# A change to a kernel

A Trainium2 kernel in raw Bass. Each change is traced through the code before it is run; then its result is given, and at the end why.

## The inputs

From the reference program:

~~~python
kernel_name = 'mk_flamingo_gated_d2_seqx_r8_46d15c'
~~~

The reference program's inputs, by name, type and shape:

~~~text
x: float32 [2, 256, 128]
ctx_1024: float32 [2, 512, 128]
mask_1x1xSxS2_bk0: bool [1, 1, 256, 512]
mask_BxSxS2_bk1: bool [2, 256, 512]
g_xattn: float32 [2]
g_ffn: float32 [2]
L0_xattn_Wq: float32 [128, 128]
L0_xattn_bq: float32 [128]
L0_xattn_Wk: float32 [128, 128]
L0_xattn_bk: float32 [128]
L0_xattn_Wv: float32 [128, 128]
L0_xattn_bv: float32 [128]
L0_xattn_Wo: float32 [128, 128]
L0_xattn_bo: float32 [128]
L0_ffn_weight: float32 [128, 128]
L1_xattn_W_Q: float32 [1024, 128]
L1_xattn_b_Q: float32 [1024]
L1_xattn_W_K: float32 [1024, 128]
L1_xattn_b_K: float32 [1024]
L1_xattn_W_V: float32 [1024, 128]
L1_xattn_b_V: float32 [1024]
L1_xattn_W_out: float32 [128, 1024]
L1_xattn_b_out: float32 [128]
L1_ffn_Wg: float32 [128, 32]
L1_ffn_W1: float32 [32, 128, 64]
L1_ffn_W2: float32 [32, 64, 128]
L1_ffn_W3: float32 [32, 128, 64]
L1_ffn_Ws1: float32 [128, 128]
L1_ffn_Ws2: float32 [128, 128]
L1_ffn_Ws3: float32 [128, 128]
~~~

## The kernel

This version passes the check below. Parts that the changes do not touch are left out, as marked.

~~~python
import concourse.bass as bass
from concourse import mybir
from contextlib import ExitStack
F32 = mybir.dt.float32
F32R = mybir.dt.float32r
BF16 = mybir.dt.bfloat16
U8 = mybir.dt.uint8
ALU = mybir.AluOpType
ACT = mybir.ActivationFunctionType
X = mybir.AxisListType.X
P = 128
B, SQ, SK = 2, 256, 512
# ... lines 13 to 15 left out
NQ = SQ // P
NK = SK // P
LN_EPS = 1e-5
COL, NCOLS = {}, 0
for _name, _n in (("bq0", 1), ("bk0", 1), ("bq00", 1), ("bk00", 1), ("bq1", 8), ("bk1", 8), ("gates", 4), ("lo_k", 1), ("lo_q", 1),
                  ("neg_half", 4), ("bv0", 1), ("bv1", 8)):
    COL[_name], NCOLS = slice(NCOLS, NCOLS + _n), NCOLS + _n
FAR = 1.7e38
# ... lines 24 to 27 left out
LEAD = 6
NS, NP, NCOL = 3, 6, 8
NV = 4
NV1 = 3
NKQ = 3
class Block:
    def __init__(self, m, layer, b, g, first):
        self.m, self.layer, self.b, self.g, self.first = m, layer, b, g, first
        self.heads, self.width, self.depth = ((4, 32, 8), (2, 64, 64))[layer]
        self.groups = (4, 8)[layer]
        self.units = self.heads * NQ
        self.end = first + self.units
# ... lines 40 to 44 left out
def make_blocks():
    blocks, first = [], 0
    for layer in range(2):
        for b in range(B):
            for g in range((4, 8)[layer]):
                blocks.append(Block(len(blocks), layer, b, g, first))
                first = blocks[-1].end
    return blocks
BLOCKS = make_blocks()
TOTAL = BLOCKS[-1].end
L1_AT = BLOCKS[8].first
# ... lines 56 to 80 stand in the diff
    for b in range(B):
        for o, job in ((1, ("turn_x", b)), (3, ("rotate", b)), (7, ("turn_xq", b)), (9, ("ffn", b)),
                       (12, ("ln", 2, b))):
            plan.setdefault(Y_DONE[0, b] + o, []).append(job)
    after = {}
# ... lines 86 to 109 left out
RING = 3
LAG = 3
# ... lines 112 to 119 stand in the diff
EXPERT_PIECES = (slice(0, 6), slice(6, 12), slice(12, HALVES))
PIECES_FROM = 14
# ... lines 122 to 128 left out
def unit(u):
    k = [k for k in BLOCKS if k.first <= u < k.end][0]
    return (k, *divmod(u - k.first, NQ))
def build(nc, a, out):
    ctx = ExitStack()
    with ctx:
        def sb(name, shape, dt=F32):
            return ctx.enter_context(nc.sbuf_tensor(name, shape, dt))
        def sem(name):
            return ctx.enter_context(nc.semaphore(name))
        bank = [ctx.enter_context(nc.psum_tensor(f"bank{i}", [P, 512], F32)) for i in range(8)]
        score_bank = bank[0:2]
        turn_bank = bank[2:4]
# ... lines 142 to 144 left out
        ident = sb("ident", [P, P])
        had = sb("had", [P, P])
        cols = sb("cols", [P, NCOLS])
        lo_k, lo_q = cols[:, COL["lo_k"]], cols[:, COL["lo_q"]]
        gates = cols[:, COL["gates"]]
        bq00, bk00 = cols[:, COL["bq00"]], cols[:, COL["bk00"]]
        bq0, bk0, bv0, bq1, bk1, bv1 = (cols[:, COL[n]] for n in ("bq0", "bk0", "bv0", "bq1", "bk1", "bv1"))
# ... lines 152 to 161 left out
        veps = sb("veps", [P, NT])
        rstd = sb("rstd", [P, NT])
# ... lines 164 to 169 stand in the diff
        probsT = sb("probsT", [P, 2, 4, NK, SQ])
# ... lines 171 to 176 stand in the diff
        w0T = shared[:, 256:768].rearrange("p (i c) -> p i c", i=4)
        mask0 = shared[:, 768:1280].bitcast(BF16).rearrange("p (t k) -> p t k", t=NQ)
        ctxT = shared[:, 1280:2304]
        v_flat = shared[:, 2304:2816].rearrange("p (k c) -> p k c", k=NK)
        we3 = shared[:, 0:HALVES * P].rearrange("p (e c) -> p e c", e=HALVES)
        parts = sb("parts", [P, 6144], F32R)
        q0 = parts[:, 0:4096].rearrange("p (g h q) -> p g h q", g=4, h=4)
        k0 = parts[:, 4096:6144].rearrange("p (g k) -> p g k", g=4)
# ... lines 185 to 187 left out
        bo0 = sb("bo0", [P, P])
# ... lines 189 to 195 left out
        bo1 = sb("bo1", [P, P])
        mask1 = sb("mask1", [P, B, NQ, SK], BF16)
        k1_high = sb("k1_high", [P, NKQ, SK], F32R)
        k1_low = sb("k1_low", [P, 2, SK], F32R)
# ... lines 200 to 212 stand in the diff
        qs = sb("qs", [P, 3, NQ])
        gateT = [xqT[0:EXPERTS, :], xq[0:EXPERTS, :, :].rearrange("p t c -> p (t c)")]
# ... lines 215 to 220 stand in the diff
        lr = sb("lr", [P, NQ])
        top8 = fs[:, 1, 0:16].rearrange("p (t c) -> p t c", t=NQ)
        room = fs[:, 1, 24:26]
        sel_b = fs[:, 1, 32:96].bitcast(BF16).rearrange("p (t e) -> p t e", t=NT)
# ... lines 225 to 245 left out
        def expert_step(low, which, d):
            if d < QUADS:
                return homes[3 * d + which][:, 256 * low:256 * low + 256]
            c = 256 * (which % 2) + 128 * low
            return homes[3 * d + which // 2][:, c:c + 128]
        def expert_part(low, which, p):
# ... lines 252 to 261 stand in the diff
        var_ready = sem("var_ready")
# ... lines 263 to 266 left out
        scored = sem("scored")
        maxed = sem("maxed")
        exped = sem("exped")
# ... lines 270 to 275 stand in the diff
        mix_half = sem("mix_half")
# ... lines 277 to 283 left out
        k_staged = [sem("k_staged0"), sem("k_staged1")]
        q_staged = [sem("q_staged0"), sem("q_staged1")]
# ... lines 286 to 326 left out
            return job_free[PLACE[job][0]], PLACE[job][1] + 1
# ... lines 328 to 333 stand in the diff
            sp.dma_start(x_sb[:, 0:NQ, :], a["x"][:, 0:NQ, :]).then_inc(ld["x0"], 16)
            sp.dma_start(ctxT[:, 0:SK], a["ctxT"][:, 0:SK]).then_inc(ld["ctx0"], 16)
# ... lines 336 to 341 stand in the diff
            sp.dma_start(bo0[:, :], a["L0_xattn_bo"].partition_broadcast(P)).then_inc(ld["bo0"], 16)
# ... lines 343 to 375 stand in the diff
            sp.dma_start(m1_u8[:, :, :, :], a["mask1"]).then_inc(ld["m1"], 16)
            sp.dma_start(w1_flat[:, :], a["w1"]).then_inc(ld["w1"], 16)
            sp.dma_start(w1_out[:, :, :], a["w1_out"]).then_inc(ld["bo1"], 16)
# ... lines 379 to 400 stand in the diff
                    sp.dma_start(q1_both[own[1 - h], s, h, :].bitcast(F32),
                                 q1_split[own[h], i, 1, :].bitcast(F32)).then_inc(q_stacked[s], 16)
            for t in sorted(PLAN):
                for j in PLAN[t]:
                    if j[0] in ("k", "q") and BLOCKS[j[1]].layer == 1:
# ... lines 406 to 437 left out
        def _(pool):
            late = [0]
            def publish_late(ins):
                late[0] += 1
                ins.then_inc(late_ready, 1)
                pool.wait_ge(late_ready, late[0])
            def rstd_of(n, b):
                pool.wait_ge(var_ready, LN[n, b] + 1)
                ts = ln_tiles(n, b)
                cols = slice(ts[0], ts[-1] + 1)
                pool.tensor_tensor(rstd[:, cols], veps[:, cols], neg_half[:, cols], ALU.pow).then_inc(rstd_ready, 1)
                if (n, b) in BY_POOL:
                    pool.wait_ge(rstd_ready, LN[n, b] + 1)
                    for i in ts:
                        pool.tensor_scalar(xn[:, i, :], x_sb[:, i, :], mv[:, i, 0:1], rstd[:, i:i + 1],
# ... lines 453 to 459 stand in the diff
                splits[0] += 1
                pool.tensor_scalar(high, full, 1.0, 1.0, ALU.mult, ALU.mult).then_inc(split_step, 1)
                pool.wait_ge(split_step, splits[0])
                pool.tensor_tensor(low, full, high.bitcast(F32), ALU.subtract).then_inc(ready, 1)
            def split_part(what, n):
# ... lines 465 to 468 left out
                    split(ctx_high[:, c], ctx_low[:, c], ctxT[:, c], ctx_split)
# ... lines 470 to 482 stand in the diff
                    for m in (22, 23):
                        pool.wait_ge((k_stacked if n < 14 else q_stacked)[m % NKQ], 64 * turns_of_stack(m))
# ... lines 485 to 488 left out
            def low_hid(e):
                if e >= 2 * STEPS - 2:
                    return
                cols = 2 * SQ if e % STEPS < QUADS else SQ
# ... lines 493 to 495 left out
                pool.tensor_tensor(hid_low[:, e % RING, 0:cols], hidT[:, e % RING, 0:cols], hid_high[:, e % RING, 0:cols].bitcast(F32),
                                   ALU.subtract).then_inc(low_hid_ready, 1)
# ... lines 498 to 509 stand in the diff
                if b:
                    pool.wait_ge(mixed, g + 1)
                pool.wait_ge(*freed(("v0", b)))
                slots, own = [x[:, :, :].rearrange("p k (h j c) -> p k h j c", h=4, j=4) for x in (val[:, g, :, :], v_flat)]
                pool.tensor_scalar(slots[:, :, :, 2 * (g % 2), :], own[:, :, :, g, :], 1.0, 1.0, ALU.mult, ALU.mult).then_inc(val_ready, 1)
            def scale_bias(layer):
                pool.wait_ge(tanh_ready, 1)
                pool.wait_ge(*((ld["bo1"], 32) if layer else (ld["bo0"], 16)))
                bo = (bo0, bo1)[layer]
                pool.tensor_scalar(bo[:, :], bo[:, :], tanh_g[:, layer:layer + 1], 1.0, ALU.mult, ALU.mult).then_inc(bias_scaled, 1)
            def add_bias(layer, b):
# ... lines 521 to 523 left out
                pool.tensor_tensor(x, x, (bo0, bo1)[layer][:, :].unsqueeze(1).to_broadcast([P, NQ, P]), ALU.add).then_inc(biased, 1)
            for t in range(-LEAD, TOTAL):
# ... lines 526 to 531 stand in the diff
                for b in range(B):
# ... lines 533 to 576 left out
        def _(act):
            act.dma_start(cols[:, :], a["cols"]).then_inc(ld["cols"], 16)
# ... lines 579 to 599 stand in the diff
                               turn_bank[u % 2][:, :].rearrange("p (k q) -> p k q", q=P),
                               ACT.Copy).then_inc(copied[u % 2], 1)
            def mix_copy(k):
                n = mixes(k)
                act.wait_ge(mixed, k.m + 1)
# ... lines 605 to 609 left out
            def job(j):
# ... lines 611 to 615 left out
                if name in ("k", "q"):
                    k = BLOCKS[j[1]]
                    cols = SK if name == "k" else SQ
                    i, row = k.m % 2, slice(k.g, k.g + 1)
                    if k.layer == 0:
                        high, sign, bias = ((high_q, lo_q, minus_bq0), (high_k, lo_k, minus_bk0))[name == "k"]
                        act.wait_ge(minus_ready, 2)
                        act.activation(high, job_bank[:, 0:cols], ACT.Identity, bias=bias[:, 0:1],
                                       scale=sign[:, 0:1]).then_inc(high_ready, 1)
# ... lines 625 to 631 stand in the diff
                            act.wait_ge(q_staged[k.m - 8], 32)
                        else:
                            act.wait_ge(q_stacked[(k.m - 2) % NKQ], 64 * turns_of_stack(k.m - 2))
                        high = q1_split[:, i, 0, :]
                    act.activation(high, job_bank[:, 0:cols], ACT.Identity, bias=bias[:, row]).then_inc(high_ready, 1)
                elif name == "kn":
                    act.activation(k1_high[:, j[1], :], job_bank[:, :], ACT.Identity, bias=bk0[:, 0:1]).then_inc(high_ready, 1)
# ... lines 639 to 668 left out
            act.wait_ge(ld["cols"], 16)
# ... lines 670 to 672 left out
            def attend(t):
                for k in BLOCKS:
                    if t == k.copy_at and (k.layer or k.g == 3):
# ... lines 676 to 684 stand in the diff
                if t == EXPERTS_AT - 1:
                    act.activation(warm[:, :], warm[:, :], ACT.Silu)
            def high_hid(e):
                cols = 2 * SQ if e % STEPS < QUADS else SQ
# ... lines 689 to 691 left out
                act.activation(hid_high[:, e % RING, 0:cols], hidT[:, e % RING, 0:cols], ACT.Copy).then_inc(high_hid_ready, 1)
# ... lines 693 to 717 left out
        def _(dve):
            steps = [0]
            def step(ins):
                steps[0] += 1
                ins.then_inc(dve_step, 1)
                dve.wait_ge(dve_step, steps[0])
# ... lines 724 to 728 left out
            def ln_stats(n, b):
# ... lines 730 to 732 left out
                cols = slice(ts[0], ts[-1] + 1)
# ... lines 734 to 739 left out
            def add_y(layer, b, gate):
# ... lines 741 to 744 left out
                dve.scalar_tensor_tensor(out=x, in0=y, scalar=tanh_g[:, gate:gate + 1], in1=x,
                                         op0=ALU.mult, op1=ALU.add).then_inc(y_used, 1)
# ... lines 747 to 769 stand in the diff
                                turn_bank[u % 2][:, :].rearrange("p (k q) -> p k q", q=P)).then_inc(copied[u % 2], 1)
            def job(j):
# ... lines 772 to 778 left out
                elif name == "unmix":
# ... lines 780 to 782 left out
                    rows = mix_rows[:, :].rearrange("p (s i g c) -> p s i g c", i=2, g=2, c=8)
                    for i in range(2):
                        r = mix_rsum[:, i, :].rearrange("p (s g) -> p s g", g=2).unsqueeze(3).to_broadcast([P, 8, 2, 8])
                        ins = dve.tensor_tensor(rows[:, :, i, :, :], slots[:, i, :, 0, :].rearrange("p (s g) c -> p s g c", g=2), r, ALU.mult)
                        ins.then_inc(*((free, 1) if i else (mix_half, 1)))
                elif name in ("kn", "qn"):
                    dve.wait_ge(high_ready, HIGHS[j])
                    if name == "kn":
                        low, bank_in, bias, high = k1_low[:, j[1], :], job_bank[:, :], bk0, k1_high[:, j[1], :]
                    else:
                        low, bank_in, bias, high = q1_split[:, j[1], 1, :], job_bank[:, 0:SQ], bq0, q1_split[:, j[1], 0, :]
                    dve.scalar_tensor_tensor(out=low, in0=bank_in, scalar=bias[:, 0:1], in1=high.bitcast(F32),
                                             op0=ALU.add, op1=ALU.subtract).then_inc(free, 1)
                elif name == "v1":
                    two, half = j[1:]
# ... lines 798 to 806 left out
                elif name in ("k", "q"):
                    k = BLOCKS[j[1]]
                    i, row = k.m % 2, slice(k.g, k.g + 1)
                    if k.layer == 0:
# ... lines 811 to 815 left out
                        for h in range(4):
                            r = slice(32 * h, 32 * h + 32)
                            ins = dve.scalar_tensor_tensor(out=q0[r, 0, h, :], in0=job_bank[r, 0:SQ], scalar=bq00[r, 0:1],
# ... lines 819 to 860 left out
            def ternary(part):
# ... lines 862 to 866 left out
                elif part == 1:
                    steps_of([dve.tensor_scalar(fq[:, :], fw[:, :], fcol[:, 2:3], None, ALU.mult),
                              dve.tensor_scalar(fs[:, 1, :], fw[:, :], fcol[:, 2:3], -0.5, ALU.mult, ALU.is_lt)])
                elif part == 2:
# ... lines 871 to 876 stand in the diff
                    dve.wait_ge(tanh_ready, 1)
# ... lines 878 to 892 left out
            def router(b, o):
# ... lines 894 to 900 left out
                if o == 7 - b:
                    dve.wait_ge(job_done, NUMBER["logits", b] + 1)
                    job_bank = job_banks[PLACE["logits", b][0]]
# ... lines 904 to 910 stand in the diff
                    steps_of([dve.max(top8[:, t, :], sc[:, t, :]) for t in range(NQ)])
                fourth = top8[:, :, TOP - 1:TOP].to_broadcast([P, NQ, EXPERTS])
# ... lines 913 to 940 left out
            dve.wait_ge(late_ready, 2)
            for j in BEFORE:
                job(j)
                if j[0] == "kn":
                    for part in range(3):
                        ternary(part)
            dve.wait_ge(mask_ready[0], 1)
# ... lines 948 to 960 stand in the diff
                    ln_stats(0, 1)
                for b in range(B):
# ... lines 963 to 1010 left out
        def _(pe):
            def turn_tiles(dst, tiles, rows=P):
                for t, src in enumerate(tiles):
                    ins = pe.transpose(dst[0:rows, t * P:t * P + P], src, ident[:, :])
                return ins
# ... lines 1016 to 1019 left out
            def job(j):
# ... lines 1021 to 1113 left out
                else:
                    pe.wait_ge(wgt_ready, j[1] + 1)
                    ins = turn_tiles(job_bank, [wgt[:, t, :] for t in range(NQ)], rows=EXPERTS)
# ... lines 1117 to 1126 stand in the diff
                        if h < 3:
                            pe.wait_ge(q0_ready, h + 1)
                        else:
                            pe.wait_ge(*freed(("q", 0)))
                    else:
# ... lines 1132 to 1151 stand in the diff
                    first, last = k.g % 2 == 0, k.g % 2 == 1
                else:
                    two, odd = divmod(k.m - 8, 2)
                    for half in range(2):
                        pe.wait_ge(*freed(("v1", two, half)))
                    v = val1[:, two % NV1, :, odd * P:odd * P + P]
                    first = last = True
# ... lines 1159 to 1183 left out
            pe.wait_ge(late_ready, 1)
            keep_busy(4)
            for j in BEFORE:
                if j[0] == "ln":
                    pe.wait_ge(ld["ident"], 16)
# ... lines 1189 to 1196 stand in the diff
                    if t == k.mix_at:
# ... lines 1198 to 1204 stand in the diff
            def up(e, which, out, ready):
                b, d = divmod(e, STEPS)
# ... lines 1207 to 1217 left out
            def down(e):
# ... lines 1219 to 1228 left out
                for i, p in enumerate(range(2 * d, min(2 * d + 2, HALVES))):
                    high, low = (hid[:, e % RING, i * SQ:(i + 1) * SQ] for hid in (hid_high, hid_low))
# ... lines 1231 to 1235 left out
            def turn_y(b):
# ... lines 1237 to 1239 left out
                turn_tiles(moe_bank[0], [tmp[:, t, :] for t in range(NQ)]).then_inc(y_turned, 1)
            for b in range(B):
                for p in range(HALVES):
                    e, n = b * STEPS + p // 2, b * HALVES + p
                    if b == 0:
                        attend(EXPERTS_AT + p)
                    if n == 0:
# ... lines 1247 to 1255 stand in the diff
                        up(e, 1, v_bank, v_ready)
                        for done in HIDDEN_AT.get(e - LAG, ()):
# ... lines 1258 to 1268 left out
def lay_out(inputs, np):
    f = {n: np.asarray(v) for n, v in inputs.items()}
    new = {}
# ... lines 1272 to 1281 stand in the diff
    w0T[:, 1, :] = f["L0_xattn_Wk"].T
    w0T[:, 2, :] = f["L0_xattn_Wv"].reshape(4, 4, 8, P).transpose(3, 1, 0, 2).reshape(P, P)
    w0T[:, 3, :] = f["L0_xattn_Wo"].reshape(P, 4, 4, 8).transpose(2, 1, 3, 0).reshape(P, P)
    new["w0T"] = w0T
    w1 = np.empty((P, 8, 3, P), np.float32)
# ... lines 1287 to 1290 left out
    for n, w, shared in (("we1", "L1_ffn_W1", "L1_ffn_Ws1"), ("we3", "L1_ffn_W3", "L1_ffn_Ws3")):
        pairs = f[w].reshape(PAIRS, 2, P, HID).transpose(2, 0, 1, 3).reshape(P, PAIRS, P)
        new[n] = np.concatenate([pairs, f[shared][:, None, :]], 1)
    pairs = f["L1_ffn_W2"].reshape(PAIRS, P, P).transpose(1, 0, 2)
    new["we2"] = np.concatenate([pairs, f["L1_ffn_Ws2"][:, None, :]], 1)
    cols = np.zeros((P, NCOLS), np.float32)
# ... lines 1297 to 1310 stand in the diff
    had = np.array([[1.0]])
    while had.shape[0] < P:
        had = np.block([[had, had], [had, -had]])
    new["hadamard"] = (had / np.sqrt(P)).astype(np.float32)
    for n in ("L0_xattn_bo", "L0_ffn_weight", "L1_xattn_b_out", "L1_ffn_Wg"):
        new[n] = f[n]
# ... lines 1317 to 1333 left out
~~~

## The check

Each version is built for the chip and then run in the instruction-level simulator with its race detector on. The run must end, and the outputs must be finite and agree with the reference within bounds. A version can fail by a data race, a semaphore race, a deadlock, NaN or inf, wrong values, a read of memory that it has not written, or a refusal by the build. The simulator fills memory that was never written with NaN and refuses most reads of bytes that still belong to an earlier tile.

## Change 1, to the kernel above

~~~diff
--- before.py
+++ after.py
@@ -56,25 +56,41 @@
 EXPERTS_AT = TOTAL - 1
 QUADS = PAIRS // 2
 STEPS = QUADS + 1
-LN01_AT = 6
+LN01_AT = 0
 Y_DONE = {(k.layer, k.b): k.out_at + 1 for k in BLOCKS if k.g == k.groups - 1}
 LATE_JOBS = {"ln": 7, "logits": 8, "rank": 13, "turn_gate": 15}
 LATE_ROUTER = {4: (0, 1), 6: (3,), 9: (6,), 10: (8, 9, 10), 13: (12,)}
 HIDDEN_AT = {e: (e,) for e in range(2 * STEPS)}
 HIDDEN_AT.update({STEPS: (), STEPS + 1: (STEPS,), STEPS + 2: (STEPS + 1,), STEPS + 3: (STEPS + 2, STEPS + 3)})
+CROSS_AT = BLOCKS[1].first
+CROSS_LEAD = 14
+def crosswise(u):
+    return CROSS_AT <= u < L1_AT
+def scores_at(u):
+    return max(u - CROSS_LEAD, 1 + (u - CROSS_AT) // 2) if crosswise(u) else u - LEAD
+S_ORDER = sorted(range(TOTAL), key=lambda u: (scores_at(u), crosswise(u), u))
+S_NUMBER = {u: n for n, u in enumerate(S_ORDER)}
+S_AT = {t: [u for u in S_ORDER if scores_at(u) == t] for t in range(-LEAD, TOTAL)}
+GATHERS = {scores_at(k.end - 1) + 1: k for k in BLOCKS[1:8]}
+def scored_block(k):
+    return 1 + max(S_NUMBER[u] for u in range(k.first, k.end))
+def turned_before(u):
+    return u if u < CROSS_AT else u - L1_AT + CROSS_AT
+def probs_slot(u):
+    return u % (NP - 1) if u < L1_AT else (u - L1_AT) % NP
 def make_plan():
     before = [("k", 0), ("kn", 0), ("ln", 0, 0), ("q", 0), ("qn", 0)]
     plan = {1: [("v0", 0)]}
     for k in BLOCKS[8:]:
         plan.setdefault(k.first - (13 if k.g or k.b else 15), []).append(("k", k.m))
         plan.setdefault(k.first - 11, []).append(("q", k.m))
-    for n, name in enumerate(("kn", "qn", "v0")):
-        plan.setdefault(LN01_AT + 7 + n, []).append((name, 1))
+    for o, name in ((3, "kn"), (6, "qn"), (8, "v0")):
+        plan.setdefault(LN01_AT + o, []).append((name, 1))
     for two in range(8):
         for half in range(2):
             plan.setdefault(BLOCKS[8 + 2 * two].first - 4 + 4 * half, []).append(("v1", two, half))
     plan.setdefault(18, []).append(("turn_fw",))
-    plan.setdefault(LN01_AT + 5, []).append(("ln", 0, 1))
+    plan.setdefault(LN01_AT + 4, []).append(("ln", 0, 1))
     for k in (BLOCKS[3], BLOCKS[7]):
         plan.setdefault(k.unmix_at, []).append(("unmix", k.b))
         plan.setdefault(k.remix_at, []).append(("remix", k.b))
@@ -112,8 +128,6 @@
 WEIGHTS_AT = dict(zip((88, 90, 92, 94, 96, 98, 106, 107, 109, 110, 112, 113, 115, 116, 118, 119, 122, 123, 124, 125, 126, 127), range(22)))
 WEIGHTS_LATER = {0: (22,), 1: (23, 24), 2: (25, 26)}
 def on_act(u):
-    if u < L1_AT:
-        return u % 5 in (1, 3, 4)
     return u % 2 == 1 or u in MORE_ON_ACT
 SPLIT_AT = dict(zip((22, 32, 42, 49, 54, 58, 62, 66, 70, 74, 77, 80),
                     [("ctx", 0), ("ctx", 1)] + [("w1", g) for g in range(8)] + [("ctx", 2), ("ctx", 3)]))
@@ -164,6 +178,7 @@
         tmp = sb("tmp", [P, NQ, P])
         masked = sb("masked", [P, NS, SK])
         probs = sb("probs", [P, NP, SK])
+        maskT = probs[:, NP - 1, :].bitcast(BF16).rearrange("p (k q) -> p k q", k=NK)
         neg_max = sb("neg_max", [P, NCOL])
         sums = sb("sums", [P, NCOL])
         rsum = sb("rsum", [P, NCOL])
@@ -171,6 +186,7 @@
         mixT = sb("mixT", [P, 2, SQ])
         mix_sums = sb("mix_sums", [P, 2, SQ])
         val1 = sb("val1", [P, NV1, NK, 2 * P])
+        nm = val1[:, 0, 2, 0:16].rearrange("p (i u) -> p i u", i=2)
         val = val1[:, 1:3, :, :].rearrange("p n k c -> p (n k c)").rearrange("p (n k c) -> p n k c", n=NV, k=NK)
         shared = sb("shared", [P, 2816])
         w00T = shared[:, 0:256].rearrange("p (i c) -> p i c", i=2)
@@ -200,13 +216,17 @@
         q1_split = sb("q1_split", [P, 2, 2, SQ], F32R)
         k1_both = sb("k1_both", [P, NKQ, 2, SK], F32R)
         high_k, high_q = k1_high[:, 2, :], x1_high[:, 0:SQ]
+        ones_row = k1_both[:, 0, 0, :].bitcast(F32)
+        row_parts = k1_both[:, 1, 1, 0:32]
         q1 = sb("q1", [P, NKQ, 2, 2, SQ], F32R)
         q1_high, q1_both = q1[:, :, :, 0, :], q1[:, :, :, 1, :]
+        zero_row = q1_high[:, 0, 0, :].bitcast(F32)
         small = sb("small", [P, 5 * P])
         fw, fq, fwT = (small[:, P * i:P * i + P] for i in range(3))
         fs = small[:, 3 * P:5 * P].rearrange("p (i c) -> p i c", i=2)
         fcol = sb("fcol", [P, 4])
         mix_rsum = fs[:, 1, 0:32].rearrange("p (i s) -> p i s", i=2)
+        ident_b, rows_turned = fs[:, 1, 32:96].bitcast(BF16), fs[:, 1, 96:128]
         xq = sb("xq", [P, NQ, P])
         mix_rows = xq[:, :, :].rearrange("p t c -> p (t c)")
         xqT = sb("xqT", [P, SQ])
@@ -215,6 +235,8 @@
         wg = sb("wg", [P, EXPERTS])
         we2 = sb("we2", [P, HALVES, P])
         m0_u8 = we2[:, 4:6, :].rearrange("p e c -> p (e c)").bitcast(U8).rearrange("p (t k) -> p t k", t=NQ)
+        unread = we2[:, 8:16, :].rearrange("p (i k) c -> p i (k c)", i=2)
+        m0T_u8 = we2[:, 6:8, :].rearrange("p e c -> p (e c)").bitcast(U8).rearrange("p (k q) -> p k q", k=NK)
         m1_u8 = we2[:, 0:4, :].rearrange("p e c -> p (e c)").bitcast(U8).rearrange("p (b t k) -> p b t k", b=B, t=NQ)
         lg = sb("lg", [P, NQ])
         ls = sb("ls", [P, NQ])
@@ -252,10 +274,12 @@
             d, i = divmod(p, 2)
             return expert_step(low, which, d)[:, i * P:(i + 1) * P]
         ld = {n: sem("ld_" + n) for n in (
-            "x0", "x1", "ctx0", "ctx1", "cols", "ident", "had", "w00", "w0", "w0v", "bo0", "m0", "w1", "bo1", "m1", "fw", "wg", "moe0", "moe1", "moe2")}
+            "x0", "x1", "ctx0", "ctx1", "cols", "ident", "had", "w00", "w0", "w0v", "bo0", "m0", "m0T", "rows", "w1", "bo1", "m1", "fw", "wg", "moe0", "moe1", "moe2")}
         late_ready = sem("late_ready")
         warm_ready = sem("warm_ready")
         mask_ready = [sem("mask0_ready"), sem("mask1_ready")]
+        maskT_ready = sem("maskT_ready")
+        ident_ready = sem("ident_ready")
         tanh_ready = sem("tanh_ready")
         fw_ready = sem("fw_ready")
         dve_step = sem("dve_step")
@@ -270,6 +294,11 @@
         recipped = sem("recipped")
         normed = sem("normed")
         turned = sem("turned")
+        gathered = sem("gathered")
+        rows_staged = sem("rows_staged")
+        rows_loaded = sem("rows_loaded")
+        crossed = sem("crossed")
+        cross_exped = sem("cross_exped")
         copied = [sem("copied0"), sem("copied1")]
         mixed = sem("mixed")
         mix_copied = sem("mix_copied")
@@ -328,6 +357,7 @@
         staged_k = nc.dram_tensor("staged_k", (B, P, 4, SK), F32R, kind="Internal").ap()
         staged_gate = nc.dram_tensor("staged_gate", (B, PAIRS, 2, SQ), F32, kind="Internal").ap()
         staged_q = nc.dram_tensor("staged_q", (B, P, 4, SQ), F32R, kind="Internal").ap()
+        staged_rows = nc.dram_tensor("staged_rows", (2, P, 32), F32, kind="Internal").ap()
         block = ctx.enter_context(nc.Block())
         @block.sync
         def _(sp):
@@ -336,6 +366,7 @@
             sp.dma_start(w0T[:, 0:2, :], a["w0T"][:, 0:2, :]).then_inc(ld["w0"], 16)
             sp.dma_start(fw[:, :], a["L0_ffn_weight"]).then_inc(ld["fw"], 16)
             sp.dma_start(m0_u8[:, :, :], a["mask0"]).then_inc(ld["m0"], 16)
+            sp.dma_start(m0T_u8[:, :, :], a["mask0T"]).then_inc(ld["m0T"], 16)
             sp.dma_start(w0T[:, 2:4, :], a["w0T"][:, 2:4, :]).then_inc(ld["w0v"], 16)
             sp.dma_start(x_sb[:, NQ:NT, :], a["x"][:, NQ:NT, :]).then_inc(ld["x1"], 16)
             sp.dma_start(ctxT[:, SK:2 * SK], a["ctxT"][:, SK:2 * SK]).then_inc(ld["ctx1"], 16)
@@ -343,33 +374,54 @@
             sp.dma_start(had[:, :], a["hadamard"]).then_inc(ld["had"], 16)
             def stage_k0(b):
                 sp.wait_ge(*freed(("kn", b)))
-                for low, src in ((0, k1_high[:, b, :]), (1, k1_low[:, b, :])):
-                    sp.dma_start(staged_k[b, :, low::2, :].bitcast(F32),
-                                 src.bitcast(F32).unsqueeze(1).to_broadcast([P, 2, SK])).then_inc(k_staged[b], 16)
+                sp.dma_start(staged_k[b, :, 0:3:2, :].bitcast(F32),
+                             k1_high[:, b, :].bitcast(F32).unsqueeze(1).to_broadcast([P, 2, SK])).then_inc(k_staged[b], 16)
+                sp.dma_start(staged_k[b, :, 1, :].bitcast(F32), k1_low[:, b, :].bitcast(F32)).then_inc(k_staged[b], 16)
             def stage_q0(b):
                 sp.wait_ge(*freed(("qn", b)))
+                sp.dma_start(staged_q[b, :, 0:2, :].bitcast(F32),
+                             q1_split[:, b, 0, :].bitcast(F32).unsqueeze(1).to_broadcast([P, 2, SQ])).then_inc(q_staged[b], 16)
+                sp.dma_start(staged_q[b, :, 2, :].bitcast(F32), q1_split[:, b, 1, :].bitcast(F32)).then_inc(q_staged[b], 16)
+            def stage_rows(k):
+                n = k.m - 1
+                sp.wait_ge(gathered, n + 1)
+                sp.dma_start(staged_rows[k.m % 2], rows_turned[:, :]).then_inc(rows_staged, 16)
+                sp.wait_ge(rows_staged, 16 * (n + 1))
+                src = staged_rows[k.m % 2].rearrange("(i l h t) c -> l h t i c", i=4, l=4, t=NQ)
                 for low in range(2):
-                    sp.dma_start(staged_q[b, :, 2 * low:2 * low + 2, :].bitcast(F32),
-                                 q1_split[:, b, low, :].bitcast(F32).unsqueeze(1).to_broadcast([P, 2, SQ])).then_inc(q_staged[b], 16)
+                    for h in range(4):
+                        p = 32 * h + 4 * low + 3
+                        sp.dma_start(q0[p:p + 1, k.m % 4, h, :].bitcast(F32).rearrange("p (t i c) -> p t i c", t=NQ, i=4),
+                                     src[low, h:h + 1]).then_inc(rows_loaded, 16)
             def stack_k0(k):
                 i, c = k.m % 4, 32 * k.g
                 sp.wait_ge(k_staged[k.b], 32)
-                if k.m >= 4:
-                    sp.wait_ge(scored, BLOCKS[k.m - 4].end)
+                if k.m == 4:
+                    sp.wait_ge(scored, scored_block(BLOCKS[0]))
+                elif k.m > 4:
+                    sp.wait_ge(crossed, BLOCKS[k.m - 4].end - CROSS_AT)
                 sp.dma_start(k0[:, i, :].bitcast(F32),
                              staged_k[k.b, c:c + 32, :, :].bitcast(F32).rearrange("c j k -> (c j) k")).then_inc(stacked0[i], 16)
             def stack_q0(k):
                 i, c = k.m % 4, 32 * k.g
                 sp.wait_ge(q_staged[k.b], 32)
-                if k.m >= 4:
-                    sp.wait_ge(scored, BLOCKS[k.m - 4].end)
+                if k.m == 4:
+                    sp.wait_ge(scored, scored_block(BLOCKS[0]))
+                elif k.m > 4:
+                    sp.wait_ge(crossed, BLOCKS[k.m - 4].end - CROSS_AT)
                 for h in range(4):
                     sp.dma_start(q0[32 * h:32 * h + 32, i, h, :].bitcast(F32),
                                  staged_q[k.b, c + 8 * h:c + 8 * h + 8, :, :].bitcast(F32)
                                  .rearrange("c j q -> (c j) q")).then_inc(stacked0[i], 16)
+            sp.wait_ge(late_ready, 4)
+            sp.dma_start(staged_k[:, :, 3, :].bitcast(F32).rearrange("b p k -> p b k"),
+                         ones_row.unsqueeze(1).to_broadcast([P, B, SK])).then_inc(ld["rows"], 16)
+            sp.dma_start(staged_q[:, :, 3, :].bitcast(F32).rearrange("b p q -> p b q"),
+                         zero_row.unsqueeze(1).to_broadcast([P, B, SQ])).then_inc(ld["rows"], 16)
             stage_k0(0)
             stage_q0(0)
-            sp.wait_ge(late_ready, 3)
+            sp.wait_ge(late_ready, 5)
+            sp.wait_ge(ld["rows"], 32)
             for k in BLOCKS[1:4]:
                 stack_k0(k)
                 stack_q0(k)
@@ -379,22 +431,28 @@
             sp.dma_start(bo1[:, :], a["L1_xattn_b_out"].partition_broadcast(P)).then_inc(ld["bo1"], 16)
             sp.dma_start(wg[:, :], a["L1_ffn_Wg"]).then_inc(ld["wg"], 16)
             stage_k0(1)
+            stage_rows(BLOCKS[1])
             stage_q0(1)
+            stage_rows(BLOCKS[2])
             for k in BLOCKS[4:8]:
                 stack_k0(k)
                 stack_q0(k)
+                if k.m >= 5:
+                    stage_rows(BLOCKS[k.m - 2])
+            stage_rows(BLOCKS[6])
+            stage_rows(BLOCKS[7])
             own = [slice(64 * h, 64 * h + 64) for h in range(2)]
             def stack_k(k):
                 i, s = k.m % 2, k.m % NKQ
                 sp.wait_ge(*freed(("k", k.m)))
-                sp.wait_ge(scored, BLOCKS[k.m - NKQ].end)
+                sp.wait_ge(scored, scored_block(BLOCKS[k.m - NKQ]))
                 for h in range(2):
                     sp.dma_start(k1_both[own[h], s, h, :].bitcast(F32), k1_low[own[h], i, :].bitcast(F32)).then_inc(k_stacked[s], 16)
                     sp.dma_start(k1_both[own[1 - h], s, h, :].bitcast(F32), k1_high[own[h], s, :].bitcast(F32)).then_inc(k_stacked[s], 16)
             def stack_q(k):
                 i, s = k.m % 2, k.m % NKQ
                 sp.wait_ge(*freed(("q", k.m)))
-                sp.wait_ge(scored, BLOCKS[k.m - NKQ].end)
+                sp.wait_ge(scored, scored_block(BLOCKS[k.m - NKQ]))
                 for h in range(2):
                     sp.dma_start(q1[own[h], s, h, :, :].bitcast(F32),
                                  q1_split[own[h], i, 0, :].bitcast(F32).unsqueeze(1).to_broadcast([64, 2, SQ])).then_inc(q_stacked[s], 16)
@@ -453,7 +511,7 @@
                                            ALU.subtract, ALU.mult).then_inc(xn_by_pool, 1)
             def norm(u):
                 pool.wait_ge(recipped, u - L1_AT + 1)
-                p = probs[:, u % NP, :]
+                p = probs[:, probs_slot(u), :]
                 pool.tensor_scalar(p, p, rsum[:, u % NCOL:u % NCOL + 1], 1.0, ALU.mult, ALU.mult).then_inc(normed, 1)
             splits = [0]
             def split(high, low, full, ready):
@@ -470,13 +528,13 @@
                 else:
                     pool.wait_ge(ld["w1"], 16)
                     if n == 4:
-                        pool.wait_ge(scored, TOTAL // 2)
+                        pool.wait_ge(crossed, L1_AT - CROSS_AT)
                     split(w1_part(0, n), w1_part(1, n), w1_full[:, n, :, :], w1_split)
             def split_weights(n):
                 d, which = divmod(n, 3)
                 pool.wait_ge(ld[f"moe{d // 3}"], 48)
                 if n < 6:
-                    pool.wait_ge(scored, TOTAL // 2)
+                    pool.wait_ge(crossed, L1_AT - CROSS_AT)
                 elif n < 12:
                     pool.wait_ge(job_done, jobs_done(range(4)))
                 elif n < 16:
@@ -498,12 +556,16 @@
             pool.memset(warm[:, :], 0.0).then_inc(warm_ready, 1)
             publish_late(pool.memset(val[:, 0, :, :], 0.0))
             publish_late(pool.memset(q0[:, 0, :, :].bitcast(F32), 0.0))
+            publish_late(pool.memset(ones_row, 1.0))
+            publish_late(pool.memset(zero_row, 0.0))
             publish_late(pool.memset(q0[:, 1:4, :, :].bitcast(F32), 0.0))
             pool.wait_ge(ld["cols"], 16)
             rstd_of(0, 0)
             pool.wait_ge(xn_ready, NQ)
             pool.wait_ge(ld["m0"], 16)
             pool.tensor_scalar(mask0[:, :, :], m0_u8[:, :, :], FAR, -FAR, ALU.mult, ALU.add).then_inc(mask_ready[0], 1)
+            pool.wait_ge(ld["m0T"], 16)
+            pool.tensor_scalar(maskT[:, :, :], m0T_u8[:, :, :], FAR, -FAR, ALU.mult, ALU.add).then_inc(maskT_ready, 1)
             pool.wait_ge(fw_ready, 1)
             publish_late(pool.memset(val[:, 1:NV, :, :], 0.0))
             def values(b, g):
@@ -526,6 +588,7 @@
                 if L1_AT <= t + LEAD - 3 < TOTAL:
                     norm(t + LEAD - 3)
                 if t in (8, 10):
+                    pool.wait_ge(ld["rows"], 32)
                     publish_late(pool.memset(q1_high[:, :, t // 10, :].bitcast(F32), 0.0))
                 if t in (10, 43):
                     scale_bias(int(t > 10))
@@ -579,21 +642,35 @@
             act.dma_start(w00T[:, :, :], a["w00T"]).then_inc(ld["w00"], 16)
             act.dma_start(ident[:, :], a["ident"]).then_inc(ld["ident"], 16)
             def exp(u):
-                act.wait_ge(maxed, u + 1)
-                if u >= NP:
-                    act.wait_ge(turned, u - NP + 1)
+                o = turned_before(u)
+                act.wait_ge(maxed, S_NUMBER[u] + 1)
+                if u < L1_AT:
+                    if u >= NP - 1:
+                        act.wait_ge(turned, u - NP + 2)
+                else:
+                    act.wait_ge(turned, max(CROSS_AT, o - NP + 1))
+                    if u == L1_AT + NP - 1:
+                        act.wait_ge(crossed, L1_AT - CROSS_AT)
                 c = u % NCOL
                 if u < L1_AT:
-                    act.activation(probs[:, u % NP, :], masked[:, u % NS, :], ACT.Exp, scale=-1.0,
+                    act.activation(probs[:, probs_slot(u), :], masked[:, o % NS, :], ACT.Exp, scale=-1.0,
                                    bias=neg_max[:, c:c + 1]).then_inc(exped, 1)
                     return
                 if u >= L1_AT + NCOL:
                     act.wait_ge(recipped, u - L1_AT - NCOL + 1)
-                act.activation(probs[:, u % NP, :], masked[:, u % NS, :], ACT.Exp, scale=-1.0,
+                act.activation(probs[:, probs_slot(u), :], masked[:, o % NS, :], ACT.Exp, scale=-1.0,
                                bias=neg_max[:, c:c + 1], accum_out=sums[:, c:c + 1]).then_inc(exped, 1)
+            def exp_crossed(u):
+                k, h, half = unit(u)
+                act.wait_ge(crossed, u - CROSS_AT + 1)
+                if k.m >= 2:
+                    act.wait_ge(mixed, k.m - 1)
+                act.activation(probsT[:, k.m % 2, h, 2 * half:2 * half + 2, :],
+                               turn_bank[u % 2][:, :].rearrange("p (k q) -> p k q", q=SQ),
+                               ACT.Exp, scale=float(k.depth) ** -0.5).then_inc(cross_exped, 1)
             def copy_turned(u):
                 k, h, qt = unit(u)
-                act.wait_ge(turned, u + 1)
+                act.wait_ge(turned, turned_before(u) + 1)
                 if k.m >= 2:
                     act.wait_ge(mixed, k.m - 1)
                 act.activation(probsT[:, k.m % 2, h, :, qt * P:qt * P + P],
@@ -625,7 +702,7 @@
                         return
                     bias = (bq1, bk1)[name == "k"]
                     if name == "k":
-                        act.wait_ge(scored, BLOCKS[k.m - NKQ].end)
+                        act.wait_ge(scored, scored_block(BLOCKS[k.m - NKQ]))
                         high = k1_high[:, k.m % NKQ, :]
                     else:
                         if k.m < 10:
@@ -676,9 +753,11 @@
                         mix_copy(k)
                 for j in PLAN.get(t - 1, ()):
                     job(j)
-                if 0 <= t + LEAD - 2 < TOTAL:
+                if 0 <= t + LEAD - 2 < TOTAL and not crosswise(t + LEAD - 2):
                     exp(t + LEAD - 2)
-                if 0 <= t - 1 < TOTAL and on_act(t - 1):
+                if crosswise(t):
+                    exp_crossed(t)
+                if 0 <= t - 1 < TOTAL and on_act(t - 1) and not crosswise(t - 1):
                     copy_turned(t - 1)
             for t in range(-LEAD, EXPERTS_AT):
                 attend(t)
@@ -747,23 +826,41 @@
                 dve.wait_ge(y_used, 2 * layer + b + 1)
             def mask_max(u):
                 k, h, qt = unit(u)
-                dve.wait_ge(scored, u + 1)
-                if u >= NS:
-                    dve.wait_ge(exped, u - NS + 1)
+                n, o = S_NUMBER[u], turned_before(u)
+                dve.wait_ge(scored, n + 1)
+                if crosswise(u):
+                    c = u - k.first
+                    if n >= 2:
+                        dve.wait_ge(maxed, n - 1)
+                    dve.tensor_tensor_reduce(out=unread[:, n % 2, :], in0=score_bank[n % 2][:, :], in1=mask0[:, qt, :],
+                                             scale=-1.0, scalar=3.0e38, op0=ALU.add, op1=ALU.min,
+                                             accum_out=nm[:, k.m % 2, c:c + 1]).then_inc(maxed, 1)
+                    return
+                if o >= NS:
+                    dve.wait_ge(exped, o - NS + 1)
                 mask = mask0[:, qt, :] if k.layer == 0 else mask1[:, k.b, qt, :]
                 c = u % NCOL
-                dve.tensor_tensor_reduce(out=masked[:, u % NS, :], in0=score_bank[u % 2][:, :], in1=mask,
+                dve.tensor_tensor_reduce(out=masked[:, o % NS, :], in0=score_bank[n % 2][:, :], in1=mask,
                                          scale=-float(k.depth) ** -0.5, scalar=3.0e38, op0=ALU.add, op1=ALU.min,
                                          accum_out=neg_max[:, c:c + 1]).then_inc(maxed, 1)
+            def gather(k):
+                n = k.m - 1
+                high, low = row_parts[:, 0:8], row_parts[:, 8:16]
+                dve.wait_ge(maxed, scored_block(k))
+                step(dve.tensor_copy(high, nm[:, k.m % 2, :]))
+                step(dve.tensor_tensor(low, nm[:, k.m % 2, :], high.bitcast(F32), ALU.subtract))
+                if n:
+                    dve.wait_ge(rows_staged, 16 * n)
+                dve.transpose(rows_turned[:, :], row_parts[:, :].bitcast(F32)).then_inc(gathered, 1)
             def recip(u):
                 c = u % NCOL
-                dve.wait_ge(exped, u + 1)
+                dve.wait_ge(exped, turned_before(u) + 1)
                 if u >= L1_AT + NCOL:
                     dve.wait_ge(normed, u - L1_AT - NCOL + 1)
                 dve.reciprocal(rsum[:, c:c + 1], sums[:, c:c + 1]).then_inc(recipped, 1)
             def copy_turned(u):
                 k, h, qt = unit(u)
-                dve.wait_ge(turned, u + 1)
+                dve.wait_ge(turned, turned_before(u) + 1)
                 if k.m >= 2:
                     dve.wait_ge(mixed, k.m - 1)
                 dve.tensor_copy(probsT[:, k.m % 2, h, :, qt * P:qt * P + P],
@@ -871,6 +968,9 @@
                     step(dve.scalar_tensor_tensor(out=fs[:, 0, :], in0=fq[:, :], scalar=0.5, in1=fs[:, 1, :],
                                                   op0=ALU.is_gt, op1=ALU.subtract))
                     dve.tensor_scalar(fq[:, :], fs[:, 0, :], fcol[:, 1:2], None, ALU.mult).then_inc(fw_ready, 1)
+                    dve.wait_ge(ld["ident"], 16)
+                    dve.tensor_copy(ident_b[:, :], ident[:, :]).then_inc(ident_ready, 1)
+                    dve.memset(row_parts[:, :].bitcast(F32), 0.0)
             def feed_forward(b, o):
                 if o == 0:
                     dve.wait_ge(projected_out, b + 1)
@@ -904,7 +1004,7 @@
                     logits = job_bank[:, 0:NQ * EXPERTS].rearrange("p (t e) -> p t e", e=EXPERTS)
                     dve.tensor_reduce(lg[:, :], logits, X, ALU.max, negate=True).then_inc(lmax_ready, 1)
                 if o == 8:
-                    dve.wait_ge(late_ready, 11)
+                    dve.wait_ge(late_ready, 13)
                     dve.wait_ge(*freed(("logits", b)))
                     step(dve.reciprocal(lr[:, :], ls[:, :]))
                     step(dve.tensor_tensor(sc[:, :, :], ex[:, :, :], lr[:, :].unsqueeze(2).to_broadcast([P, NQ, EXPERTS]), ALU.mult))
@@ -948,13 +1048,15 @@
             for t in range(-LEAD, EXPERTS_AT):
                 if t + LEAD - 1 == TOTAL // 2:
                     dve.wait_ge(mask_ready[1], B * NQ)
-                if 0 <= t + LEAD - 1 < TOTAL:
-                    mask_max(t + LEAD - 1)
+                for u in S_AT.get(t - 1, ()):
+                    mask_max(u)
+                if t in GATHERS:
+                    gather(GATHERS[t])
                 if L1_AT <= t + LEAD - 3 < TOTAL:
                     recip(t + LEAD - 3)
                 for j in PLAN.get(t - 1, ()):
                     job(j)
-                if 0 <= t - 1 < TOTAL and not on_act(t - 1):
+                if 0 <= t - 1 < TOTAL and not on_act(t - 1) and not crosswise(t - 1):
                     copy_turned(t - 1)
                 if t == LN01_AT:
                     dve.wait_ge(ld["x1"], 16)
@@ -1117,10 +1219,11 @@
                 ins.then_inc(job_done, 1)
             def scores(u):
                 k, h, qt = unit(u)
-                dst = score_bank[u % 2][:, :]
+                n = S_NUMBER[u]
+                dst = score_bank[n % 2][:, :]
                 i, q = k.m % 2, slice(qt * P, qt * P + P)
-                if u >= 2:
-                    pe.wait_ge(maxed, u - 1)
+                if n >= 2:
+                    pe.wait_ge(maxed, n - 1)
                 if k.layer == 0:
                     if k.m == 0:
                         pe.wait_ge(*freed(("k", 0)))
@@ -1132,20 +1235,43 @@
                         pe.wait_ge(stacked0[k.m % 4], 80 * turns_of_stack0(k.m))
                     pe.matmul(dst, q0[:, k.m % 4, h, q], k0[:, k.m % 4, :], start=True, stop=True).then_inc(scored, 1)
                 else:
-                    pe.wait_ge(late_ready, 8)
+                    pe.wait_ge(late_ready, 10)
                     s = k.m % NKQ
                     pe.wait_ge(k_stacked[s], 64 * turns_of_stack(k.m))
                     pe.wait_ge(q_stacked[s], 64 * turns_of_stack(k.m))
                     pe.matmul(dst, q1_high[:, s, h, q], k1_high[:, s, :], start=True, stop=False)
                     pe.matmul(dst, q1_both[:, s, h, q], k1_both[:, s, h, :], start=False, stop=True).then_inc(scored, 1)
             def turn(u):
+                o = turned_before(u)
                 pe.wait_ge(*((exped, u + 1) if u < L1_AT else (normed, u - L1_AT + 1)))
-                if u >= 2:
-                    pe.wait_ge(copied[u % 2], u // 2)
-                turn_tiles(turn_bank[u % 2], [probs[:, u % NP, i * P:i * P + P] for i in range(NK)]).then_inc(turned, 1)
+                if o >= 2:
+                    pe.wait_ge(copied[u % 2], o // 2)
+                if u in (L1_AT, L1_AT + 1):
+                    pe.wait_ge(cross_exped, u - 1 - CROSS_AT)
+                turn_tiles(turn_bank[u % 2], [probs[:, probs_slot(u), i * P:i * P + P] for i in range(NK)]).then_inc(turned, 1)
+            def cross(u):
+                k, h, half = unit(u)
+                dst = turn_bank[u % 2]
+                if u == k.first:
+                    pe.wait_ge(rows_loaded, 128 * k.m)
+                if u < CROSS_AT + 2:
+                    pe.wait_ge(maskT_ready, 1)
+                    pe.wait_ge(ident_ready, 1)
+                    pe.wait_ge(copied[u % 2], CROSS_AT // 2)
+                else:
+                    pe.wait_ge(cross_exped, u - CROSS_AT - 1)
+                pe.matmul(dst[:, :], ident_b[:, :], maskT[:, 2 * half:2 * half + 2, :], start=True, stop=True, skip_group_check=True)
+                for n in range(2):
+                    c = (2 * half + n) * P
+                    ins = pe.matmul(dst[:, n * SQ:n * SQ + SQ], k0[:, k.m % 4, c:c + P], q0[:, k.m % 4, h, :],
+                                    start=False, stop=True, skip_group_check=True)
+                ins.then_inc(crossed, 1)
             def mix(k):
-                for i in range(2):
-                    pe.wait_ge(copied[i], k.end // 2)
+                if crosswise(k.first):
+                    pe.wait_ge(cross_exped, k.end - CROSS_AT)
+                else:
+                    for i in range(2):
+                        pe.wait_ge(copied[i], turned_before(k.end - 1) // 2 + 1)
                 if k.layer == 0:
                     pe.wait_ge(val_ready, k.m + 1)
                     v = val[:, k.g, :, :]
@@ -1189,8 +1315,8 @@
                 job(j)
                 keep_busy({"kn": 1, "ln": 1, "qn": 4}.get(j[0], 0))
             def attend(t):
-                if 0 <= t + LEAD < TOTAL:
-                    scores(t + LEAD)
+                for u in S_AT.get(t, ()):
+                    scores(u)
                 for j in PLAN.get(t, ()):
                     job(j)
                 for k in BLOCKS:
@@ -1198,7 +1324,9 @@
                         mix(k)
                     if t == k.out_at and (k.layer or k.g == 3):
                         project_out(k)
-                if 0 <= t < TOTAL:
+                if crosswise(t):
+                    cross(t)
+                elif 0 <= t < TOTAL:
                     turn(t)
             for t in range(-LEAD, EXPERTS_AT):
                 attend(t)
@@ -1247,9 +1375,9 @@
                         pe.wait_ge(maxed, TOTAL)
                         pe.wait_ge(*freed(("ln", 3, 0)))
                     if n == 2:
-                        pe.wait_ge(copied[0], TOTAL // 2)
+                        pe.wait_ge(copied[0], turned_before(TOTAL) // 2)
                     if n == 3:
-                        pe.wait_ge(copied[1], TOTAL // 2)
+                        pe.wait_ge(copied[1], turned_before(TOTAL) // 2)
                     if p % 2 == 0:
                         up(e, 0, u_bank, u_ready)
                     if p % 2 or p == PAIRS:
@@ -1272,10 +1400,12 @@
     new["x"] = f["x"].reshape(NT, P, P).transpose(1, 0, 2)
     new["ctxT"] = f["ctx_1024"].reshape(B * SK, P).T
     new["mask0"] = f["mask_1x1xSxS2_bk0"].reshape(NQ, P, SK).transpose(1, 0, 2)
+    new["mask0T"] = f["mask_1x1xSxS2_bk0"].reshape(SQ, NK, P).transpose(2, 1, 0)
     new["mask1"] = f["mask_BxSxS2_bk1"].reshape(B, NQ, P, SK).transpose(2, 0, 1, 3)
     w00T = np.empty((P, 2, P), np.float32)
     for i, n in enumerate(("L0_xattn_Wq", "L0_xattn_Wk")):
         w00T[:, i, :] = np.repeat(f[n][0:32].T, 4, axis=1)
+        w00T[:, i, 3::4] = 0.0
     new["w00T"] = w00T
     w0T = np.empty((P, 4, P), np.float32)
     w0T[:, 0, :] = f["L0_xattn_Wq"].T
@@ -1297,14 +1427,15 @@
     for n, w in (("bq0", "L0_xattn_bq"), ("bk0", "L0_xattn_bk")):
         cols[:, COL[n]] = f[w].reshape(P, 1)
         cols[:, COL[n + "0"]] = np.repeat(f[w][0:32], 4)[:, None]
+        cols[3::4, COL[n + "0"]] = 1.0 if n == "bk0" else 0.0
     for n, w in (("bq1", "L1_xattn_b_Q"), ("bk1", "L1_xattn_b_K")):
         cols[:, COL[n]] = f[w].reshape(8, P).T
     cols[:, COL["bv0"]] = f["L0_xattn_bv"].reshape(4, 4, 8).transpose(1, 0, 2).reshape(P, 1)
     cols[:, COL["bv1"]] = f["L1_xattn_b_V"].reshape(8, P).T
     cols[:, COL["gates"]] = np.concatenate([f["g_xattn"], f["g_ffn"]])
     row = np.arange(P)
-    cols[:, COL["lo_k"]] = np.where(row % 2, -1.0, 0.0)[:, None]
-    cols[:, COL["lo_q"]] = np.where(row // 2 % 2, -1.0, 0.0)[:, None]
+    cols[:, COL["lo_k"]] = np.where(row % 4 == 1, -1.0, 0.0)[:, None]
+    cols[:, COL["lo_q"]] = np.where(row % 4 == 2, -1.0, 0.0)[:, None]
     cols[:, COL["neg_half"]] = -0.5
     new["cols"] = cols
     new["ident"] = np.eye(P, dtype=np.float32)
~~~

### Trace

1. Hunks in order.
- Plan: `LN01_AT` 6→0, `CROSS_AT`, `scores_at`, `S_ORDER`, `S_AT`, `GATHERS`, `turned_before`, `probs_slot`; kn/qn/v0/ln of b=1 move to t=3/6/8/4.
- `on_act`: the layer-0 case goes.
- Aliases: `maskT` in probs slot 5, `nm` in `val1` slot 0, `ones_row` and `row_parts` in `k1_both`, `zero_row` in `q1_high`, `ident_b` and `rows_turned` in `fs`, `unread` and `m0T_u8` in `we2`.
- Semaphores: `maskT_ready`, `ident_ready`, `gathered`, `rows_staged`, `rows_loaded`, `crossed`, `cross_exped`, ld `m0T` and `rows`; DRAM `staged_rows`.
- SP: constant rows, three-way stacks, `stage_rows`.
- Pool: two memsets, `maskT`, new waits.
- ACT: `exp` renumbered, `exp_crossed`.
- DVE: crosswise `mask_max`, `gather`, `ident_b`, memset of `row_parts`, late count 13.
- PE: `scores`, `turn`, `cross`, `mix`, late count 10.
- Layout: `mask0T`, w00T, biases, lo masks.

2. Numbers. Layer 0 has 8 blocks of 8 units, so L1_AT=64, TOTAL=128, CROSS_AT=8. `scores_at`: u=0..7 gives -6..1; u=8,9 give 1; u=15 gives 4; u=22 gives 8, u=23 gives 9; u=24 gives 10; u=63 gives 49; u=64 gives 58. The order is monotone in u, so `S_NUMBER[u]` equals u and `scored_block(k)` equals k.end. Score bank parity is unchanged.

3. Algebra. k rows j=0..3 are high, low, high, one; q rows are high, high, low, zero. The product is three terms, and row 3 adds 0 while maxima are taken. Afterwards rows 32h+3 and 32h+7 hold the high and low parts of -max(s+mask). Block 0 gets the same form: w00T `3::4` is 0, bk00 is 1, bq00 is 0, lo is -1 only at rows 1 (k) and 2 (q). `cross` yields s + mask - max, and exp scales by depth^-0.5, so values are at most about 1. A wholly masked row gives -FAR+FAR=0, uniform as before.

4. Does the row path place the right query? The 32×32 transpose puts column c=8·low+2h+t of partition 32i+r at row 32i+c, column r. `(i l h t) c` with i=4, l=4, t=2 gives h=4, 128 rows. The destination `(t i c)` is t·128+32i+r, the query number. Columns 16..31 come from the memset of `row_parts`, so nothing unwritten is read.

5. PSUM in `cross`. The identity matmul with start=True writes 512 columns, setting written bits over the whole bank. The two F32R matmuls with start=False add into 256 columns each; the Trainium skill on PSUM says a matmul without the first flag adds where the bit is set. Key columns (2·half+n)·128 match `probsT[..., 2*half:2*half+2, :]`. `ident_b` is 64 fp32 words, 128 bf16: right size.

6. Turn banks. u=8 waits `copied[0]` 4, u=9 `copied[1]` 4: block 0 is evacuated. u=10 waits `cross_exped` 1, which is unit 8. `turn(64)` waits 55, unit 62; `turn(65)` waits 56, unit 63. Parity of u and u-56 agrees; `turn(66)`, o=10, waits copied 5, covering four block-0 copies and unit 64. `mix` at k.end=68 waits 11//2+1=6 per parity. The final count is 72//2=36.

7. Probs and masked slots. Layer 0 uses u%5, so slot 5 stays `maskT`; u=5 waits turned 1. Unit 69 is the first to take slot 5 and waits `crossed` 56. Unit 70 waits turned max(8,9)=9, unit 64. `masked[o % NS]` waits exped o-2, counted over non-crosswise exps only: consistent.

8. Can `rows_loaded` 128·m be met by the next block's DMAs? SP does not wait for the loads, so this is open at first sight. Block 2's increments need gather 2, needing `mask_max(23)`, needing `scores(23)` at PE t=9. PE passes `cross(8)`'s wait of 128 at t=8. For block k the last score is at first-7 and the preceding block's cross starts at first-8, through block 7 (49 against 48). The wait always precedes the increments, and the reuse of `staged_rows[k.m % 2]` follows the same chain.

9. `rows_turned`: gather waits `rows_staged` 16n before rewriting, and one staging DMA is in flight at a time. `row_parts` is overwritten by `stack_k(10)`, after SP passed `stage_rows(BLOCKS[7])` and its gathered wait. `ones_row` and `zero_row` are read by the `ld["rows"]` DMAs; SP and Pool both wait 32 before overwriting.

10. q0/k0 reuse. Block 4 takes slot 0, read only by block 0's scores: `scored` 8. Block 5 waits `crossed` 8, block 7 waits 24. Weight splits into the same memory wait `crossed` 56. The maximum rows are written after the block's scores, by gathered → maxed → scored.

11. Deadlock on SP. stack 5 needs unit 15 (t=15), then rows 3 (gather t=18, wanted at 24); stack 6 needs unit 23, wanted by scores at 34; rows 4 come at t=26, wanted at 32; stack 7 needs unit 31, wanted at 42; rows 5, 6, 7 at t=34, 42, 50, wanted at 40, 48, 56. Early: kn(1) at t=3 is freed before rows 1 is wanted at 8, and qn(1) at 6 before rows 2. No cycle.

12. ACT at t=8 issues `exp_crossed(8)` before `copy_turned(7)`. `cross(8)` needs only `copied[0]`, fed by DVE's unit 6 under `u % 2` unless MORE_ON_ACT names it. A `mix(0)` on PE at t=8 would close a cycle, as it waits `copied[1]` 4. `mix_at` is left out; this stays unproved.

13. Pool. The `publish_late` count rises by two ahead of every later one: SP 3→5, PE 8→10, DVE 11→13 agree. Split w1 4 at t=62 waits PE t=63; layer-1 block 11's k job at t=63 needs only group 3, split at t=58. That closes.

14. Remaining aliases. `nm` is last read at t=50, and v1 first arrives at t=60. `unread` alternates and waits maxed n-1. `fs` use, the `v_flat` overwrite by v0(1) at t=8, and the dtype handling of `mask0T` lie in lines left out.

15. Same-engine DVE order: each step in `gather` that feeds the next is waited through `step`; the memset of `row_parts` is followed by many waited DVE results before t=5. The transpose is in 32×32 blocks, SBUF to SBUF, as the Trainium skill on VectorE allows.

16. Weighing: no printed line shows a fault. The riskiest new access is the DMA of maxima into `q0`, closed by `pe.wait_ge(rows_loaded, 128 * k.m)` with the PE order of step 8. Residual doubt lies in unseen `mix_at`, `fs` and `v_flat` lines, a hang being the leading alternative. The forecast is a pass.

Verdict before the run: it passes the check (chance of passing: 75 in 100).

### Result

The version passed the check.

## Why change 1 passed

A near version failed with a data race:

~~~text
RaceCondition: Single-core race (core 0)
WRITE(val1) without proper synchronization with prior op WRITE(val1) which is DVE instruction #48, but this WRITE is only synchronized with DVE instructions through #47.
Prior Instruction I-1935 : DVE TENSOR_TENSOR_REDUCE_ADD_MIN wait:S[scored]>=9 out=[dt.float32@val1_set:[[3072, 128], [1, 512]], dt.float32@val1_set+520:[[3072, 128], [1, 1]]] in=[dt.float32@bank0_set:[[512, 128], [1, 512]], dt.bfloat16@shared_set+1536:[[5632, 128], [1, 512]], 300000000000000000000000000000000000000, -1] isa_opcode=174 verify=True op_name=TENSOR_TENSOR_REDUCE_ADD_MIN rd1_en=True subdim=0 shape=CustomDveShape.TTSS imm2=0.0 row=1 perf_max=0 stateful=False 
[cut]
~~~

From that version to this one (the hunks that bear on the fault; one other is left out):

~~~diff
--- before.py
+++ after.py
@@ -187,5 +187,4 @@
         mix_sums = sb("mix_sums", [P, 2, SQ])
         val1 = sb("val1", [P, NV1, NK, 2 * P])
-        unread = val1[:, 0, 0:2, :].rearrange("p k c -> p (k c)")
         nm = val1[:, 0, 2, 0:16].rearrange("p (i u) -> p i u", i=2)
         val = val1[:, 1:3, :, :].rearrange("p n k c -> p (n k c)").rearrange("p (n k c) -> p n k c", n=NV, k=NK)
@@ -237,4 +236,5 @@
         we2 = sb("we2", [P, HALVES, P])
         m0_u8 = we2[:, 4:6, :].rearrange("p e c -> p (e c)").bitcast(U8).rearrange("p (t k) -> p t k", t=NQ)
+        unread = we2[:, 8:16, :].rearrange("p (i k) c -> p i (k c)", i=2)
         m0T_u8 = we2[:, 6:8, :].rearrange("p e c -> p (e c)").bitcast(U8).rearrange("p (k q) -> p k q", k=NK)
         m1_u8 = we2[:, 0:4, :].rearrange("p e c -> p (e c)").bitcast(U8).rearrange("p (b t k) -> p b t k", b=B, t=NQ)
@@ -831,5 +831,7 @@
                 if crosswise(u):
                     c = u - k.first
-                    dve.tensor_tensor_reduce(out=unread, in0=score_bank[n % 2][:, :], in1=mask0[:, qt, :],
+                    if n >= 2:
+                        dve.wait_ge(maxed, n - 1)
+                    dve.tensor_tensor_reduce(out=unread[:, n % 2, :], in0=score_bank[n % 2][:, :], in1=mask0[:, qt, :],
                                              scale=-1.0, scalar=3.0e38, op0=ALU.add, op1=ALU.min,
                                              accum_out=nm[:, k.m % 2, c:c + 1]).then_inc(maxed, 1)
~~~

The easiest place to break was the discarded output of the crosswise `mask_max`. The near version sent it to one buffer, `val1[:, 0, 0:2, :]`. The message names that write: prior I-1935 waits `S[scored]>=9`, so it is unit 8. It writes 512 words at the start of `val1` and its minimum at offset 520, which is `nm` for block 1, column 0. The later write, likely unit 9, was ordered only through DVE #47. That fits PE's `pe.wait_ge(maxed, n - 1)`: score 9 vouches for maxima through unit 7 only.

The passing version writes `unread[:, n % 2, :]` and first executes `dve.wait_ge(maxed, n - 1)`. Unit 10 therefore reuses unit 8's half after `maxed` reaches 9, and unit 9 uses the other half. The scratch has also moved to `we2[:, 8:16, :]`. Each minimum goes to its own `nm` column, which is reused only two blocks later.

The deciding rule comes from the message: two DVE writes to the same bytes need an order, from a wait or an explicit drain, even though both are on one engine. The skill pages call the queue strict FIFO and measure only a read after a write as stale, so chip harm from this dead output is not run. The message is cut.

The trace in hindsight. The forecast was right. Step 14 decided this risk in a few words, "`unread` alternates and waits maxed n-1", which is the closing code; step 16 ranked another access, the maxima written into `q0`, as riskiest. Recounted: `scores_at` gives 8, 9, 10, 49 and 58 for units 22, 23, 24, 63 and 64; 8 DMAs of 16 make 128; `mix` at end 68 waits 6; the last count is 36. Steps 12 and 14 rested on left-out lines (`mix_at`, the `fs` and `v_flat` uses), and step 15 guessed at intervening DVE work. The pass settles those doubts for the simulator. The trace did not ask what orders later loads of `we2` behind the scratch writes; those lines are left out.

To carry over. When a reduce's full-width output is thrown away into scratch, check that each write to those bytes waits for the previous one to complete, even on one engine; alternating halves need a wait on the write two back, or an explicit drain.
